# Moving the x_df difference and the mj_lo remainder from GpSimd to VectorE in the projection phase

A Trainium2 kernel in raw Bass, reviewed for correctness before it was run.

## The reference

~~~python
import numpy as np
import jax
import jax.numpy as jnp
def _softmax(x, axis=-1):
    return jax.nn.softmax(x, axis=axis)
def _gelu(x):
    return jax.nn.gelu(x, approximate=True)
def _silu(x):
    return jax.nn.silu(x)
def _sigmoid(x):
    return jax.nn.sigmoid(x)
def _layernorm(x, axis=-1, eps=1e-5):
    m = jnp.mean(x, axis=axis, keepdims=True)
    v = jnp.var(x, axis=axis, keepdims=True)
    return (x - m) / jnp.sqrt(v + eps)
def _scatter_add(tgt, idx, src, axis=0):
    return tgt.at[idx].add(src)
def _segment_sum(src, seg, n):
    return jax.ops.segment_sum(src, seg, n)
kernel_name = 'mk_adj_resnorm_d1_adj_512_8852c8'
def setup_inputs(seed: int = 0):
    np.random.seed(seed)
    _w = jnp.asarray
    def _rec_inputs():
        import jax
        import jax.numpy as jnp
        _gk = jax.random.key(seed)
        x = -0.000929 + 1 * jax.random.normal(jax.random.fold_in(_gk, 1), (8, 2048, 512), jnp.float32)
        _a = jax.random.bernoulli(jax.random.fold_in(_gk, 2), 0.0078125, (2048, 2048))
        adj = _a.astype(jnp.int32)
        return x, adj
    x, adj = _rec_inputs()
    def _L0_gnn_setup():
        import jax, jax.numpy as jnp
        import numpy as np
        B, K, DIN, DOUT = (32, 64, 512, 512)
        key = jax.random.key(seed)
        k1, k2, k3, k4 = jax.random.split(key, 4)
        x = jax.random.normal(k1, (B, K, DIN), dtype=jnp.float32)
        adj = jax.random.randint(k2, (K, K), 0, 2, dtype=jnp.int32)
        W = jax.random.normal(k3, (DOUT, 2 * DIN), dtype=jnp.float32) * 0.02
        b = jax.random.normal(k4, (DOUT,), dtype=jnp.float32) * 0.02
        return {'x': x, 'adj': adj, 'W': W, 'b': b}
    _L0_gnn_all = _L0_gnn_setup()
    _L0_gnn_in = {k: v for k, v in _L0_gnn_all.items() if k in ('W', 'b', )}
    del _L0_gnn_all
    return {
        "x": x,
        "adj": adj,
        "L0_gnn_W": _L0_gnn_in["W"],
        "L0_gnn_b": _L0_gnn_in["b"],
    }
def reference(x, adj, L0_gnn_W, L0_gnn_b):
    import jax
    import jax.numpy as jnp
    def _L0_gnn_ref(x, adj, W, b):
        import jax, jax.numpy as jnp
        import numpy as np
        B, K, DIN, DOUT = (32, 64, 512, 512)
        Din = x.shape[-1]
        Wi, Wj = (W[:, :Din], W[:, Din:])
        mi = jnp.einsum('bkd,od->bko', x, Wi)
        mj = jnp.einsum('bkd,od->bko', x, Wj)
        a = adj.astype(x.dtype)
        deg = a.sum(axis=1)
        out = deg[None, :, None] * (mi + b) + jnp.einsum('ij,bjo->bio', a, mj)
        return out
    x = _layernorm(x + _L0_gnn_ref(x, adj, L0_gnn_W, L0_gnn_b), axis=-1)
    return x
_drawn_inputs = setup_inputs
def setup_inputs(seed=0):
    import zlib
    import numpy as np
    out = dict(_drawn_inputs(seed))
    spreads = {}
    factors = {}
    for name, (base, spread) in spreads.items():
        noise = np.random.default_rng([zlib.crc32(name.encode()), seed]).standard_normal(out[name].shape)
        drawn = base * np.exp(spread * noise) if base else spread * noise
        out[name] = jnp.asarray(drawn.astype(out[name].dtype))
    for name, factor in factors.items():
        out[name] = (out[name] * factor).astype(out[name].dtype)
    return out
~~~

## The kernel before

This version passed the check below.

~~~python
import concourse.bass as bass
from concourse import mybir
from contextlib import ExitStack
def bass_adj_resnorm(nc, x, xt, adjt, wt, b, out):
    fp32 = mybir.dt.float32
    fp32r = mybir.dt.float32r
    bf16 = mybir.dt.bfloat16
    i32 = mybir.dt.int32
    u32 = mybir.dt.uint32
    i8 = mybir.dt.int8
    ALU = mybir.AluOpType
    ACT = mybir.ActivationFunctionType
    AX = mybir.AxisListType
    NB, N, D = x.shape
    DO = wt.shape[2]
    P = 128
    NT = N // P
    DK = D // P
    IB = N // DO
    TPB = DO // P
    GT = 4
    AB = 4
    NG = NT // GT
    NP = NT // 2
    TILES = NB * NT
    WARM_UP = 28
    NATIVE = 2
    LN = 7
    EPS = 1e-5
    HI_BITS = 0xFFFFF000
    S = 4096.0
    x_tiles = x.rearrange("b (t p) d -> (b t) p d", p=P)
    out_tiles = out.rearrange("b (t p) d -> (b t) p d", p=P)
    ctx = ExitStack()
    with ctx:
        def sb(name, shape, dt):
            return ctx.enter_context(nc.sbuf_tensor(name, shape, dt))
        def pb(name):
            return ctx.enter_context(nc.psum_tensor(name, [P, 512], fp32))
        def sem(name):
            return ctx.enter_context(nc.semaphore(name))
        mi_dram = nc.dram_tensor("mi_dram", [TILES, P, DO], fp32, kind="Internal").ap()
        adjT8 = sb("adjT8", [P, NT, N], i8)
        adjT = [sb(f"adjT{s}", [P, NT, P], fp32r) for s in range(2)]
        mj_hi = sb("mj_hi", [P, NT, DO], fp32r)
        mj_lo = sb("mj_lo", [P, NT, DO], fp32r)
        W_hi = sb("W_hi", [P, 2 * DK, DO], fp32r)
        W_lo = sb("W_lo", [P, 2 * DK, DO], fp32r)
        W_df = sb("W_df", [P, 2 * DK, DO], fp32r)
        x_raw = [sb(f"x_raw{s}", [P, D], fp32) for s in range(2)]
        x_top = sb("x_top", [P, D], fp32)
        x_hi = [sb(f"x_hi{s}", [P, D], fp32r) for s in range(2)]
        x_lo = [sb(f"x_lo{s}", [P, D], fp32r) for s in range(2)]
        x_df = [sb(f"x_df{s}", [P, D], fp32r) for s in range(2)]
        cross = [sb(f"cross{h}", [P, DO], fp32) for h in range(2)]
        mj = sb("mj", [P, DO], fp32)
        mi = sb("mi", [P, DO], fp32)
        mi_in = [sb(f"mi_in{s}", [P, DO], fp32) for s in range(2)]
        r = [sb(f"r{s}", [P, D], fp32) for s in range(GT)]
        adj_in = [sb(f"adj_in{s}", [P, DO], i32) for s in range(AB)]
        deg_part = [sb(f"deg_part{s}", [P, DO], fp32r) for s in range(2)]
        bias = sb("bias", [P, DO], fp32)
        deg = sb("deg", [P, NT], fp32)
        ones = sb("ones", [P, 2], fp32r)
        warm = sb("warm", [P, P], bf16)
        stats = sb("stats", [P, 6], fp32)
        mean_var = sb("mean_var", [P, 2], fp32)
        var_eps = sb("var_eps", [P, 1], fp32)
        std = sb("std", [P, 1], fp32)
        inv0 = sb("inv0", [P, 1], fp32)
        newton = sb("newton", [P, 2], fp32)
        inv_std = sb("inv_std", [P, 1], fp32)
        main_ps = [pb(f"main_ps{h}") for h in range(2)]
        cross_ps = [pb(f"cross_ps{h}") for h in range(2)]
        agg_ps = [pb(f"agg_ps{s}") for s in range(2)]
        deg_ps = pb("deg_ps")
        w_stage = [r[0], r[1], r[2], r[3], mi_in[0], mi_in[1], x_top, mi]
        scratch = [adjT8[:, 2 * q:2 * q + 2, N // 2:N].bitcast(fp32) for q in range(NT // 2)]
        w_top = scratch
        x_first = [adj_in[2][:, :].bitcast(fp32), adj_in[3][:, :].bitcast(fp32)]
        def halves(ap):
            return ap.rearrange("p (a d) -> p a d", a=2)
        w_loaded = [sem(f"w_loaded{c}") for c in range(2 * DK)]
        w_top_ready = sem("w_top_ready")
        w_hi_ready = sem("w_hi_ready")
        w_lo_ready = sem("w_lo_ready")
        w_ready = sem("w_ready")
        x_first_loaded = [sem(f"x_first_loaded{s}") for s in range(NATIVE)]
        b_loaded = sem("b_loaded")
        x_loaded = [sem(f"x_loaded{s}") for s in range(2)]
        x_top_ready = sem("x_top_ready")
        x_rest_ready = sem("x_rest_ready")
        x_parts_ready = sem("x_parts_ready")
        x_df_ready = sem("x_df_ready")
        cross_done = sem("cross_done")
        cross_ready = sem("cross_ready")
        main_done = sem("main_done")
        mj_ready = sem("mj_ready")
        mj_hi_ready = sem("mj_hi_ready")
        mj_lo_ready = sem("mj_lo_ready")
        mi_ready = sem("mi_ready")
        mi_stored = sem("mi_stored")
        mi_loaded = [sem(f"mi_loaded{s}") for s in range(2)]
        r_loaded = [sem(f"r_loaded{s}") for s in range(GT)]
        adj_loaded = [sem(f"adj_loaded{s}") for s in range(AB)]
        adj_cast = sem("adj_cast")
        deg_part_ready = sem("deg_part_ready")
        deg_in_psum = sem("deg_in_psum")
        deg_ready = sem("deg_ready")
        adjT_ready = sem("adjT_ready")
        zeroed = sem("zeroed")
        mib_ready = sem("mib_ready")
        res_ready = sem("res_ready")
        agg_done = sem("agg_done")
        sum_ready = sem("sum_ready")
        ln_step = sem("ln_step")
        std_ready = sem("std_ready")
        norm_ready = sem("norm_ready")
        out_stored = [sem(f"out_stored{s}") for s in range(GT)]
        block = ctx.enter_context(nc.Block())
        CHUNKS = IB * NT
        PROJ_CHUNKS = [0, 0, 2, 2, 2, 2, 2, 2, 2, 2, 2, 2, 2, 2, 2, 2]
        AGG_CHUNKS = [4, 3, 3, 3, 3, 4, 4, 4, 4, 4, 0, 0, 0, 0, 0, 0]
        def proj_chunks(t):
            first = sum(PROJ_CHUNKS[:t])
            return range(first, first + PROJ_CHUNKS[t])
        def agg_chunks(i):
            first = sum(PROJ_CHUNKS) + sum(AGG_CHUNKS[:i])
            return range(first, first + AGG_CHUNKS[i])
        def over_batches(eng, batch):
            batch(0)
            with eng.Fori(1, NB - 1) as bt:
                batch(bt)
            batch(NB - 1)
        def over_groups(eng, zero, final, group):
            if zero:
                for g in range(NG):
                    group(g)
            elif final:
                with eng.Fori(0, NG - 1) as g:
                    group(g)
                group(NG - 1)
            else:
                with eng.Fori(0, NG) as g:
                    group(g)
        def known(*v):
            return all(isinstance(a, int) for a in v)
        @block.sync
        def _(sp):
            def load_chunk(c):
                if c >= AB:
                    sp.wait_ge(adj_cast, c - AB + 1)
                    sp.wait_ge(deg_part_ready, c - AB + 1)
                sp.dma_start(adj_in[c % AB][:, :], adjt[c // NT, c % NT]).then_inc(adj_loaded[c % AB], 16)
            def store_mi(n):
                sp.wait_ge(mi_ready, n + 1)
                sp.dma_start(mi_dram[n], mi[:, :]).then_inc(mi_stored, 16)
            sp.dma_start(x_first[0], xt[0]).then_inc(x_first_loaded[0], 16)
            for c in range(DK, 2 * DK):
                sp.dma_start(w_stage[c][:, :], wt[c]).then_inc(w_loaded[c], 16)
            sp.dma_start(x_first[1], xt[1]).then_inc(x_first_loaded[1], 16)
            for c in range(DK):
                sp.dma_start(w_stage[c][:, :], wt[c]).then_inc(w_loaded[c], 16)
            for s in range(2):
                sp.dma_start(x_raw[s][:, :], xt[NATIVE + s]).then_inc(x_loaded[s], 16)
            sp.dma_start(bias[:, :], b.partition_broadcast(P)).then_inc(b_loaded, 16)
            for c in range(2):
                load_chunk(c)
            for n in range(NATIVE):
                sp.wait_ge(main_done, NATIVE + n + 1)
                load_chunk(2 + n)
                store_mi(n)
            def load_mi(m, u):
                sp.dma_start(mi_in[u % 2][:, :], mi_dram[m]).then_inc(mi_loaded[u % 2], 16)
            def load_r(m, u):
                sp.dma_start(r[u][:, :], x_tiles[m]).then_inc(r_loaded[u], 16)
            def batch(bt):
                zero = known(bt) and bt == 0
                base = NT * bt
                def proj(g):
                    for u in range(GT):
                        if zero and GT * g + u < NATIVE:
                            continue
                        if zero:
                            for c in proj_chunks(GT * g + u):
                                load_chunk(c + AB)
                        store_mi(base + GT * g + u)
                over_groups(sp, zero, False, proj)
                sp.wait_ge(mi_stored, 16 * (base + 2))
                for u in range(2):
                    load_mi(base + u, u)
                for u in range(GT - 1):
                    if not zero:
                        sp.wait_ge(out_stored[u], 16 * NG * bt)
                    load_r(base + u, u)
                def agg(g):
                    for u in range(GT):
                        i = GT * g + u
                        m = base + i
                        begin = known(g) and g == 0
                        ending = known(g) and g == NG - 1
                        if begin and u == 0:
                            sp.wait_ge(mi_stored, 16 * (base + NT))
                        if not (ending and u >= GT - 2):
                            sp.wait_ge(res_ready, m + 1)
                            load_mi(m + 2, u)
                        if not (ending and u >= 1):
                            if not (zero and begin and u == 0):
                                sp.wait_ge(out_stored[(u + 3) % GT], 16 * (NG * bt + g + (u + 3) // GT))
                            load_r(m + 3, (u + 3) % GT)
                        if zero:
                            for c in agg_chunks(i):
                                if c + AB < CHUNKS:
                                    load_chunk(c + AB)
                        sp.wait_ge(norm_ready, m + 1)
                        sp.dma_start(out_tiles[m], r[u][:, :]).then_inc(out_stored[u], 16)
                agg(0)
                if zero:
                    for g in range(1, NG - 1):
                        agg(g)
                else:
                    with sp.Fori(1, NG - 1) as g:
                        agg(g)
                agg(NG - 1)
            over_batches(sp, batch)
            for u in range(GT):
                sp.wait_ge(out_stored[u], 16 * NG * NB)
        @block.gpsimd
        def _(pool):
            pool.memset(warm[:, :], 0.0).then_inc(zeroed, 1)
            pool.memset(ones[:, :].bitcast(fp32), 1.0).then_inc(zeroed, 1)
            def difference(n, s):
                pool.wait_ge(x_parts_ready, 2 * (n - NATIVE) + 2)
                pool.tensor_tensor(x_df[s][:, :], x_top[:, :], x_lo[s][:, :].bitcast(fp32),
                                   ALU.subtract).then_inc(x_df_ready, 1)
            def rest_of_mj(n, t):
                pool.wait_ge(mj_hi_ready, n + 1)
                pool.tensor_tensor(mj_lo[:, bass.ds(t, 1), :].rearrange("p t d -> p (t d)"), mj[:, :],
                                   mj_hi[:, bass.ds(t, 1), :].rearrange("p t d -> p (t d)").bitcast(fp32),
                                   ALU.subtract).then_inc(mj_lo_ready, 1)
            def add_bias(m, u, turn):
                pool.wait_ge(mi_loaded[u % 2], turn)
                pool.tensor_tensor(mi_in[u % 2][:, :], mi_in[u % 2][:, :], bias[:, :], ALU.add).then_inc(mib_ready, 1)
            difference(NATIVE, 0)
            def batch(bt):
                zero = known(bt) and bt == 0
                final = known(bt) and bt == NB - 1
                def proj(g):
                    for u in range(GT):
                        if zero and GT * g + u < NATIVE:
                            continue
                        n = NT * bt + GT * g + u
                        if not (final and known(g) and g == NG - 1 and u == GT - 1):
                            difference(n + 1, (u + 1) % 2)
                        rest_of_mj(n, GT * g + u)
                over_groups(pool, zero, final, proj)
                if zero:
                    pool.wait_ge(b_loaded, 16)
                with pool.Fori(0, NP) as k:
                    for u in range(2):
                        add_bias(NT * bt + 2 * k + u, u, 16 * (NP * bt + k + 1))
            over_batches(pool, batch)
        @block.tensor
        def _(pe):
            def project_native(n, h):
                into = main_ps[h] if n == 0 else cross_ps[h]
                if h == 0:
                    pe.wait_ge(x_first_loaded[n], 16)
                for k in range(DK):
                    c = (1 - h) * DK + k
                    if n == 0:
                        pe.wait_ge(w_loaded[c], 16)
                    last = nc.tensor.matmul(into[:, :], x_first[n][:, k * P:(k + 1) * P], w_stage[c][:, :],
                                            start=(k == 0), stop=(k == DK - 1))
                last.then_inc(main_done, 1)
            def project(n, s, h, first):
                half = 1 - h
                if first:
                    pe.wait_ge(w_ready, (h + 1) * DK)
                if h == 0:
                    pe.wait_ge(x_df_ready, n - NATIVE + 1)
                if first:
                    pe.wait_ge(mj_ready if h == 0 else mi_ready, NATIVE)
                else:
                    pe.wait_ge(cross_ready, 2 * (n - NATIVE) - 1 + h)
                for k in range(DK):
                    last = nc.tensor.matmul(cross_ps[h][:, :], x_df[s][:, k * P:(k + 1) * P],
                                            W_df[:, half * DK + k, :], start=(k == 0), stop=(k == DK - 1))
                last.then_inc(cross_done, 1)
                if first:
                    pe.wait_ge(w_hi_ready, (h + 1) * DK)
                    pe.wait_ge(w_lo_ready, (h + 1) * DK)
                pe.wait_ge(mj_ready if h == 0 else mi_ready, n)
                for k in range(DK):
                    nc.tensor.matmul(main_ps[h][:, :], x_hi[s][:, k * P:(k + 1) * P],
                                     W_hi[:, half * DK + k, :], start=(k == 0), stop=False)
                    last = nc.tensor.matmul(main_ps[h][:, :], x_lo[s][:, k * P:(k + 1) * P],
                                            W_lo[:, half * DK + k, :], start=False, stop=(k == DK - 1))
                last.then_inc(main_done, 1)
            def degrees(q):
                pe.wait_ge(deg_part_ready, NT * (q + 1))
                for t in range(TPB):
                    last = nc.tensor.matmul(deg_ps[:, 2 * t:2 * t + 2], deg_part[q % 2][:, t * P:(t + 1) * P], ones[:, :],
                                            start=True, stop=True)
                last.then_inc(deg_in_psum, 1)
            def aggregate(bt, i, s, first, wait_free):
                m = NT * bt + i
                if wait_free:
                    pe.wait_ge(sum_ready, m - 1)
                pe.wait_ge(adjT_ready, m + 1)
                if first:
                    pe.wait_ge(mj_lo_ready, NT * bt + NT - 1 - NATIVE)
                for j in range(NT):
                    if first and j == NT - 1:
                        pe.wait_ge(mj_lo_ready, NT * bt + NT - NATIVE)
                    for part in (mj_hi, mj_lo):
                        last = nc.tensor.matmul(agg_ps[s][:, :], adjT[s][:, j, :], part[:, j, :],
                                                start=(j == 0 and part is mj_hi),
                                                stop=(j == NT - 1 and part is mj_lo))
                last.then_inc(agg_done, 1)
            def batch(bt):
                zero = known(bt) and bt == 0
                final = known(bt) and bt == NB - 1
                def proj(g):
                    for u in range(GT):
                        if zero and GT * g + u < NATIVE:
                            continue
                        n = NT * bt + GT * g + u
                        for h in range(2):
                            project(n, u % 2, h, zero and GT * g + u == NATIVE)
                            if zero and g == 2 and u == 3 and h == 0:
                                degrees(0)
                over_groups(pe, zero, False, proj)
                if zero:
                    for i in range(NT):
                        if i == 2:
                            degrees(1)
                        if i == 7:
                            degrees(2)
                        if i == 11:
                            degrees(3)
                        aggregate(0, i, i % 2, i == 0, i >= 2)
                else:
                    for i in range(2):
                        aggregate(bt, i, i, i == 0, True)
                    with pe.Fori(1, NP) as k:
                        for i in range(2):
                            aggregate(bt, 2 * k + i, i, False, True)
            pe.wait_ge(zeroed, 2)
            with pe.Fori(0, WARM_UP // 4) as _:
                for _ in range(4):
                    nc.tensor.matmul(agg_ps[0][:, 0:P], warm[:, :], warm[:, :], start=True, stop=True)
            for h in range(2):
                for n in range(NATIVE):
                    project_native(n, h)
            over_batches(pe, batch)
        @block.scalar
        def _(act):
            def copy_w_hi(c, order):
                act.wait_ge(w_top_ready, order + 1)
                nc.scalar.activation(halves(W_hi[:, c, :]), w_top[order], ACT.Copy).then_inc(w_hi_ready, 1)
            def native_mj_hi(n):
                act.wait_ge(main_done, n + 1)
                nc.scalar.activation(mj_hi[:, n, :], (main_ps if n == 0 else cross_ps)[0][:, :],
                                     ACT.Copy).then_inc(mj_hi_ready, 1)
            def native_mi(n):
                act.wait_ge(main_done, NATIVE + n + 1)
                if n:
                    act.wait_ge(mi_stored, 16 * n)
                nc.scalar.activation(mi[:, :], (main_ps if n == 0 else cross_ps)[1][:, :],
                                     ACT.Copy).then_inc(mi_ready, 1)
            def parts(n, s):
                act.wait_ge(x_top_ready, n - NATIVE + 1)
                if not (known(n) and n < NATIVE + 2):
                    act.wait_ge(main_done, 2 * n - 2)
                nc.scalar.activation(x_hi[s][:, :], x_top[:, :], ACT.Copy).then_inc(x_parts_ready, 1)
                act.wait_ge(x_rest_ready, n - NATIVE + 1)
                nc.scalar.activation(x_lo[s][:, :], x_raw[s][:, :], ACT.Copy, scale=S).then_inc(x_parts_ready, 1)
            def load_x(n, s):
                act.wait_ge(x_parts_ready, 2 * (n - NATIVE) - 2)
                act.dma_start(x_raw[s][:, :], xt[n]).then_inc(x_loaded[s], 16)
            def take_cross(n, h):
                act.wait_ge(cross_done, 2 * (n - NATIVE) + 1 + h)
                act.wait_ge(mj_ready if h == 0 else mi_ready, n)
                nc.scalar.activation(cross[h][:, :], cross_ps[h][:, :], ACT.Copy).then_inc(cross_ready, 1)
            def top_of_mj(n, t):
                act.wait_ge(mj_ready, n + 1)
                nc.scalar.activation(mj_hi[:, bass.ds(t, 1), :].rearrange("p t d -> p (t d)"), mj[:, :],
                                     ACT.Copy).then_inc(mj_hi_ready, 1)
            def cast_chunk(c):
                s = c % AB
                act.wait_ge(adj_loaded[s], 16 * (c // AB + 1))
                q, j = c // NT, c % NT
                nc.scalar.activation(adjT8[:, j, q * DO:(q + 1) * DO], adj_in[s][:, :], ACT.Copy).then_inc(adj_cast, 1)
            def widen(i, s, chunks):
                if chunks is not None:
                    act.wait_ge(adj_cast, chunks)
                nc.scalar.activation(adjT[s][:, :, :], adjT8[:, :, bass.ds(i * P, P)], ACT.Copy).then_inc(adjT_ready, 1)
            def root(m):
                act.wait_ge(ln_step, LN * m + 3)
                nc.scalar.activation(std[:, :], var_eps[:, :], ACT.Sqrt).then_inc(std_ready, 1)
            for order in range(DK):
                copy_w_hi(DK + order, order)
            native_mj_hi(0)
            copy_w_hi(0, DK)
            native_mj_hi(1)
            parts(NATIVE, 0)
            load_x(NATIVE + 2, 0)
            native_mi(0)
            for order in range(1, DK):
                copy_w_hi(order, DK + order)
            native_mi(1)
            def batch(bt):
                zero = known(bt) and bt == 0
                final = known(bt) and bt == NB - 1
                def proj(g):
                    last_group = known(g) and g == NG - 1
                    for u in range(GT):
                        t = GT * g + u
                        n = NT * bt + t
                        if zero and t < NATIVE:
                            continue
                        if not (final and last_group and u == GT - 1):
                            parts(n + 1, (u + 1) % 2)
                        take_cross(n, 0)
                        if not (final and last_group and u >= GT - 3):
                            load_x(n + 3, (u + 1) % 2)
                        if zero:
                            for c in proj_chunks(t)[:-1]:
                                cast_chunk(c)
                        take_cross(n, 1)
                        top_of_mj(n, t)
                        if zero:
                            cast_chunk(proj_chunks(t)[-1])
                        if last_group and u in (0, 2):
                            widen(u // 2, u // 2, NT if zero else None)
                over_groups(act, zero, True, proj)
                if zero:
                    for i in range(NT):
                        for c in agg_chunks(i):
                            cast_chunk(c)
                        if i < NT - 2:
                            act.wait_ge(agg_done, i + 1)
                            widen(i + 2, i % 2, NT * ((i + 2) // TPB + 1))
                        root(i)
                else:
                    with act.Fori(0, NP - 1) as k:
                        for i in range(2):
                            m = NT * bt + 2 * k + i
                            act.wait_ge(agg_done, m + 1)
                            widen(2 * k + i + 2, i, None)
                            root(m)
                    for i in range(2):
                        root(NT * bt + NT - 2 + i)
            over_batches(act, batch)
        @block.vector
        def _(dve):
            def split_w(c, order):
                top = w_top[order]
                dve.wait_ge(w_loaded[c], 16)
                nc.vector.tensor_scalar(top.bitcast(u32), halves(w_stage[c][:, :]).bitcast(u32),
                                        HI_BITS, None, ALU.bitwise_and).then_inc(w_top_ready, 1)
                dve.wait_ge(w_top_ready, order + 1)
                nc.vector.tensor_tensor(halves(W_lo[:, c, :]), halves(w_stage[c][:, :]), top,
                                        ALU.subtract).then_inc(w_lo_ready, 1)
                dve.wait_ge(w_lo_ready, order + 1)
                nc.vector.scalar_tensor_tensor(halves(W_df[:, c, :]), top, 1.0 / S,
                                               halves(W_lo[:, c, :]).bitcast(fp32),
                                               ALU.mult, ALU.subtract).then_inc(w_ready, 1)
            def native_mj_lo(n):
                dve.wait_ge(main_done, n + 1)
                dve.wait_ge(mj_hi_ready, n + 1)
                nc.vector.tensor_tensor(mj_lo[:, n, :], (main_ps if n == 0 else cross_ps)[0][:, :],
                                        mj_hi[:, n, :].bitcast(fp32), ALU.subtract).then_inc(mj_ready, 1)
            def split_x(n, s, turn):
                dve.wait_ge(x_loaded[s], turn)
                if not (known(n) and n == NATIVE):
                    dve.wait_ge(x_parts_ready, 2 * (n - NATIVE))
                    dve.wait_ge(x_df_ready, n - NATIVE)
                nc.vector.tensor_scalar(x_top[:, :].bitcast(u32), x_raw[s][:, :].bitcast(u32),
                                        HI_BITS, None, ALU.bitwise_and).then_inc(x_top_ready, 1)
                dve.wait_ge(x_top_ready, n - NATIVE + 1)
                nc.vector.tensor_tensor(x_raw[s][:, :], x_raw[s][:, :], x_top[:, :],
                                        ALU.subtract).then_inc(x_rest_ready, 1)
            def combine_mj(n):
                dve.wait_ge(main_done, 2 * n + 1)
                dve.wait_ge(cross_ready, 2 * (n - NATIVE) + 1)
                if not (known(n) and n == NATIVE):
                    dve.wait_ge(mj_lo_ready, n - NATIVE)
                nc.vector.scalar_tensor_tensor(mj[:, :], main_ps[0][:, :], 1.0 + 1.0 / S, cross[0][:, :],
                                               ALU.mult, ALU.subtract).then_inc(mj_ready, 1)
            def combine_mi(n):
                dve.wait_ge(main_done, 2 * n + 2)
                dve.wait_ge(cross_ready, 2 * (n - NATIVE) + 2)
                dve.wait_ge(mi_stored, 16 * n)
                nc.vector.scalar_tensor_tensor(mi[:, :], main_ps[1][:, :], 1.0 + 1.0 / S, cross[1][:, :],
                                               ALU.mult, ALU.subtract).then_inc(mi_ready, 1)
            def count_chunk(c):
                s = c % AB
                dve.wait_ge(adj_loaded[s], 16 * (c // AB + 1))
                q = c // NT
                part = deg_part[q % 2]
                if c % NT == 0:
                    if q >= 2:
                        dve.wait_ge(deg_in_psum, q - 1)
                    nc.vector.tensor_copy(part[:, :], adj_in[s][:, :]).then_inc(deg_part_ready, 1)
                else:
                    dve.wait_ge(deg_part_ready, c)
                    nc.vector.tensor_tensor(part[:, :], part[:, :].bitcast(fp32), adj_in[s][:, :],
                                            ALU.add).then_inc(deg_part_ready, 1)
            def take_degrees(q):
                dve.wait_ge(deg_in_psum, q + 1)
                nc.vector.tensor_copy(deg[:, q * TPB:(q + 1) * TPB],
                                      deg_ps[:, 0:2 * TPB].rearrange("p (t c) -> p t c", c=2)[:, :, 0]
                                      ).then_inc(deg_ready, 1)
            def residual(m, i, u, turn):
                dve.wait_ge(mib_ready, m + 1)
                dve.wait_ge(r_loaded[u], turn)
                if known(m) and m < NT:
                    dve.wait_ge(deg_ready, m // TPB + 1)
                nc.vector.scalar_tensor_tensor(r[u][:, :], mi_in[u % 2][:, :], deg[:, bass.ds(i, 1)], r[u][:, :],
                                               ALU.mult, ALU.add).then_inc(res_ready, 1)
            def normalise(m, u, s):
                dve.wait_ge(res_ready, m + 1)
                dve.wait_ge(agg_done, m + 1)
                nc.vector.tensor_tensor(r[u][:, :], agg_ps[s][:, :], r[u][:, :], ALU.add).then_inc(sum_ready, 1)
                dve.drain()
                nc.vector.bn_stats(stats[:, :], r[u][:, :]).then_inc(ln_step, 1)
                dve.drain()
                nc.vector.bn_aggr(mean_var[:, :], stats[:, :]).then_inc(ln_step, 1)
                dve.wait_ge(ln_step, LN * m + 2)
                nc.vector.tensor_scalar_add(var_eps[:, :], mean_var[:, 1:2], EPS).then_inc(ln_step, 1)
                dve.wait_ge(std_ready, m + 1)
                nc.vector.reciprocal(inv0[:, :], std[:, :]).then_inc(ln_step, 1)
                dve.wait_ge(ln_step, LN * m + 4)
                nc.vector.scalar_tensor_tensor(newton[:, 0:1], inv0[:, :], var_eps[:, :], inv0[:, :],
                                               ALU.mult, ALU.mult).then_inc(ln_step, 1)
                dve.wait_ge(ln_step, LN * m + 5)
                nc.vector.tensor_scalar(newton[:, 1:2], newton[:, 0:1], -0.5, 1.5,
                                        ALU.mult, ALU.add).then_inc(ln_step, 1)
                dve.wait_ge(ln_step, LN * m + 6)
                nc.vector.tensor_tensor(inv_std[:, :], inv0[:, :], newton[:, 1:2], ALU.mult).then_inc(ln_step, 1)
                dve.wait_ge(ln_step, LN * m + 7)
                nc.vector.tensor_scalar(r[u][:, :], r[u][:, :], mean_var[:, 0:1], inv_std[:, :],
                                        ALU.subtract, ALU.mult).then_inc(norm_ready, 1)
            for order in range(DK):
                split_w(DK + order, order)
            native_mj_lo(0)
            split_w(0, DK)
            native_mj_lo(1)
            split_x(NATIVE, 0, 16)
            for order in range(1, DK):
                split_w(order, DK + order)
            split_x(NATIVE + 1, 1, 16)
            def batch(bt):
                zero = known(bt) and bt == 0
                final = known(bt) and bt == NB - 1
                def proj(g):
                    for u in range(GT):
                        t = GT * g + u
                        n = NT * bt + t
                        if zero and t < NATIVE:
                            continue
                        combine_mj(n)
                        if not (final and known(g) and g == NG - 1 and u >= GT - 2):
                            split_x(n + 2, u % 2, 16 * (NP * bt + 2 * g + u // 2 + 1))
                        if zero:
                            for c in proj_chunks(t)[:-1]:
                                count_chunk(c)
                        combine_mi(n)
                        if zero:
                            count_chunk(proj_chunks(t)[-1])
                        if zero and g == 3 and u == 1:
                            take_degrees(0)
                over_groups(dve, zero, final, proj)
                base = NT * bt
                residual(base, 0, 0, 16 * (NG * bt + 1))
                def agg(g):
                    for u in range(GT):
                        i = GT * g + u
                        m = base + i
                        if zero:
                            for c in agg_chunks(i):
                                count_chunk(c)
                            if i == 2:
                                take_degrees(1)
                            if i == 7:
                                take_degrees(2)
                            if i == 11:
                                take_degrees(3)
                        ending = known(g) and g == NG - 1 and u == GT - 1
                        if not ending:
                            residual(m + 1, i + 1, (u + 1) % GT, 16 * (NG * bt + g + 1 + (u + 1) // GT))
                        normalise(m, u, u % 2)
                if zero:
                    for g in range(NG):
                        agg(g)
                else:
                    with dve.Fori(0, NG - 1) as g:
                        agg(g)
                    agg(NG - 1)
            over_batches(dve, batch)
def kernel(**inputs):
    import numpy as _np
    import concourse.bacc as _bacc
    from concourse import mybir as _mybir
    from concourse.bass_utils import run_bass_kernel_spmd as _run
    x = _np.asarray(inputs["x"])
    adj = _np.asarray(inputs["adj"])
    w = _np.asarray(inputs["L0_gnn_W"])
    nb, n, d = x.shape
    do = w.shape[0]
    p = 128
    laid = {
        "x": x,
        "xt": x.reshape(nb * n // p, p, d // p, p).transpose(0, 3, 2, 1).reshape(nb * n // p, p, d),
        "adjt": adj.reshape(n // do, do, n // p, p).transpose(0, 2, 3, 1),
        "wt": w.reshape(do, 2 * d // p, p).transpose(1, 2, 0),
        "b": _np.asarray(inputs["L0_gnn_b"]),
    }
    nc = _bacc.Bacc("TRN2", target_bir_lowering=False, num_devices=1, dynamic_dma_scratch_size=4096)
    arrays, args = {}, []
    for name in ("x", "xt", "adjt", "wt", "b"):
        a = _np.ascontiguousarray(laid[name])
        arrays[f"in_{name}"] = a
        args.append(nc.dram_tensor(f"in_{name}", a.shape, _mybir.dt.from_np(a.dtype), kind="ExternalInput").ap())
    args.append(nc.dram_tensor("out_0", x.shape, _mybir.dt.float32, kind="ExternalOutput").ap())
    bass_adj_resnorm(nc, *args)
    r = _run(nc, [arrays], core_ids=[0])
    return r.results[0]["out_0"]
~~~

## The change

The change takes the two elementwise subtractions of each projection tile off GpSimd, which leaves that engine only its two opening memsets and the bias additions. VectorE now builds `x_df` inside `split_x`, as `x_top - S * rest`, straight from the in-place remainder in `x_raw`, so it no longer waits for ScalarE's `x_lo`. It also computes `mj_lo` after `combine_mj`. Semaphore waits are added on TensorE, on ScalarE's load queue and on VectorE to replace the ordering that the GpSimd step used to carry.

~~~diff
--- before.py
+++ after.py
@@ -228,33 +228,13 @@
         @block.gpsimd
         def _(pool):
             pool.memset(warm[:, :], 0.0).then_inc(zeroed, 1)
             pool.memset(ones[:, :].bitcast(fp32), 1.0).then_inc(zeroed, 1)
-            def difference(n, s):
-                pool.wait_ge(x_parts_ready, 2 * (n - NATIVE) + 2)
-                pool.tensor_tensor(x_df[s][:, :], x_top[:, :], x_lo[s][:, :].bitcast(fp32),
-                                   ALU.subtract).then_inc(x_df_ready, 1)
-            def rest_of_mj(n, t):
-                pool.wait_ge(mj_hi_ready, n + 1)
-                pool.tensor_tensor(mj_lo[:, bass.ds(t, 1), :].rearrange("p t d -> p (t d)"), mj[:, :],
-                                   mj_hi[:, bass.ds(t, 1), :].rearrange("p t d -> p (t d)").bitcast(fp32),
-                                   ALU.subtract).then_inc(mj_lo_ready, 1)
             def add_bias(m, u, turn):
                 pool.wait_ge(mi_loaded[u % 2], turn)
                 pool.tensor_tensor(mi_in[u % 2][:, :], mi_in[u % 2][:, :], bias[:, :], ALU.add).then_inc(mib_ready, 1)
-            difference(NATIVE, 0)
             def batch(bt):
                 zero = known(bt) and bt == 0
-                final = known(bt) and bt == NB - 1
-                def proj(g):
-                    for u in range(GT):
-                        if zero and GT * g + u < NATIVE:
-                            continue
-                        n = NT * bt + GT * g + u
-                        if not (final and known(g) and g == NG - 1 and u == GT - 1):
-                            difference(n + 1, (u + 1) % 2)
-                        rest_of_mj(n, GT * g + u)
-                over_groups(pool, zero, final, proj)
                 if zero:
                     pool.wait_ge(b_loaded, 16)
                 with pool.Fori(0, NP) as k:
                     for u in range(2):
@@ -289,8 +269,10 @@
                 last.then_inc(cross_done, 1)
                 if first:
                     pe.wait_ge(w_hi_ready, (h + 1) * DK)
                     pe.wait_ge(w_lo_ready, (h + 1) * DK)
+                if h == 0:
+                    pe.wait_ge(x_parts_ready, 2 * (n - NATIVE) + 2)
                 pe.wait_ge(mj_ready if h == 0 else mi_ready, n)
                 for k in range(DK):
                     nc.tensor.matmul(main_ps[h][:, :], x_hi[s][:, k * P:(k + 1) * P],
                                      W_hi[:, half * DK + k, :], start=(k == 0), stop=False)
@@ -377,8 +359,9 @@
                 act.wait_ge(x_rest_ready, n - NATIVE + 1)
                 nc.scalar.activation(x_lo[s][:, :], x_raw[s][:, :], ACT.Copy, scale=S).then_inc(x_parts_ready, 1)
             def load_x(n, s):
                 act.wait_ge(x_parts_ready, 2 * (n - NATIVE) - 2)
+                act.wait_ge(x_df_ready, n - NATIVE - 1)
                 act.dma_start(x_raw[s][:, :], xt[n]).then_inc(x_loaded[s], 16)
             def take_cross(n, h):
                 act.wait_ge(cross_done, 2 * (n - NATIVE) + 1 + h)
                 act.wait_ge(mj_ready if h == 0 else mi_ready, n)
@@ -481,8 +464,18 @@
                                         HI_BITS, None, ALU.bitwise_and).then_inc(x_top_ready, 1)
                 dve.wait_ge(x_top_ready, n - NATIVE + 1)
                 nc.vector.tensor_tensor(x_raw[s][:, :], x_raw[s][:, :], x_top[:, :],
                                         ALU.subtract).then_inc(x_rest_ready, 1)
+                dve.wait_ge(x_rest_ready, n - NATIVE + 1)
+                if not (known(n) and n < NATIVE + 2):
+                    dve.wait_ge(cross_done, 2 * (n - NATIVE) - 2)
+                nc.vector.scalar_tensor_tensor(x_df[s][:, :], x_raw[s][:, :], -S, x_top[:, :],
+                                               ALU.mult, ALU.add).then_inc(x_df_ready, 1)
+            def rest_of_mj(n, t):
+                dve.wait_ge(mj_hi_ready, n + 1)
+                nc.vector.tensor_tensor(mj_lo[:, bass.ds(t, 1), :].rearrange("p t d -> p (t d)"), mj[:, :],
+                                        mj_hi[:, bass.ds(t, 1), :].rearrange("p t d -> p (t d)").bitcast(fp32),
+                                        ALU.subtract).then_inc(mj_lo_ready, 1)
             def combine_mj(n):
                 dve.wait_ge(main_done, 2 * n + 1)
                 dve.wait_ge(cross_ready, 2 * (n - NATIVE) + 1)
                 if not (known(n) and n == NATIVE):
@@ -563,8 +556,9 @@
                             continue
                         combine_mj(n)
                         if not (final and known(g) and g == NG - 1 and u >= GT - 2):
                             split_x(n + 2, u % 2, 16 * (NP * bt + 2 * g + u // 2 + 1))
+                        rest_of_mj(n, t)
                         if zero:
                             for c in proj_chunks(t)[:-1]:
                                 count_chunk(c)
                         combine_mi(n)
~~~

## The check

The check is the build for the chip, then a run in the instruction-level simulator with its race detector on. The run must end, and the outputs must be finite and agree with the reference within bounds. The ways it can end:

A. it passes
B. a data race: two accesses to the same memory (SBUF, PSUM or DRAM) that nothing orders, a PSUM bank conflict among them
C. a semaphore race: a wait that different increments can meet, or an increment or clear that is not ordered with a wait and can change what the wait sees
D. deadlock or hang: instructions wait on each other for ever, whether the build finds the cycle, the simulator stops, or the run times out
E. NaN or inf turns up in an output or on the way
F. wrong values: finite, but they differ from the reference by more than the check allows
G. a read of memory that was never written or still holds another tile's data, or an access out of bounds
H. the build refuses the kernel: no space, an operand or instruction that the hardware rules do not allow, or a check of the builder such as low-precision accumulation
I. the chip stops the program with an error

## The review, before the run

N below is NATIVE = 2. Tiles n run from 2 to 127.

**x_raw.** It gains a reader: VectorE's `x_df` op for tile n. The next writer is the DMA for tile n+2. `load_x(n)` now has `act.wait_ge(x_df_ready, n - NATIVE - 1)`, which is the count after tile n-2. The old `x_parts_ready` wait covers ScalarE's read. For n = 4 the values are 1 and 2, both met by tile 2. Closed.

**x_top.** `split_x(n)` overwrites it after `x_parts_ready >= 2(n-N)` and `x_df_ready >= n-N`. Both readers of tile n-1 are therefore finished. The same-engine read after write is covered by the waits on `x_top_ready` and `x_rest_ready`.

**x_df[s].** The last reader is TensorE's cross product of tile n-2, both halves. `cross_done` is 2(n-2-N)+2 = 2(n-N)-2 after it, exactly the new wait. The guard skips n = 2 and 3, the first uses of the two slots.

**x_hi and x_lo.** TensorE used to learn of these through `x_df_ready`, because GpSimd waited on `x_parts_ready`. That implication is gone. The new `pe.wait_ge(x_parts_ready, 2 * (n - NATIVE) + 2)` sits before the first main product, and h = 1 follows in program order. ScalarE's overwrite still waits for `main_done >= 2n-2`.

**mj, mj_hi, mj_lo.** `rest_of_mj(n)` waits for `mj_hi_ready >= n+1`. ScalarE raises that after `mj_ready >= n+1`, so VectorE's own write of `mj` is also ordered. `combine_mj(n+1)` waits for `mj_lo_ready >= n+1-N`. Overwriting `mj_lo` in a later batch follows all sixteen `normalise` calls, each of which waits on `agg_done`. `aggregate` still sees 14 increments in batch 0 and 16 per batch after it.

**Deadlock, the place deserving the least trust.** VectorE's order in tile n is `combine_mj(n)`, `split_x(n+2)`, `rest_of_mj(n)`, `combine_mi(n)`.
- `split_x(n+2)` needs `cross_done >= 2(n-N)+2`, the h = 1 cross product of tile n. That needs the h = 0 main product, `mj_ready >= n`, and `cross_ready >= 2(n-N)`. The last traces back to `combine_mi(n-2)`. None of these lies later in VectorE's order.
- It also needs `parts(n+1)`, the first ScalarE step of tile n, which uses `split_x(n+1)` from VectorE's tile n-1.
- `rest_of_mj(n)` needs `top_of_mj(n)`. Ahead of that, ScalarE runs `load_x(n+3)`, which needs `x_df` of n+1 from VectorE's tile n-1. It also runs `take_cross(n, 1)`, which needs `mi_ready >= n` from `combine_mi(n-1)`.
- In batch 0, ScalarE casts chunk 2(t-2) before `top_of_mj`, while VectorE counts that chunk only after `rest_of_mj`. The cast needs only the load. That load waited on chunk 2(t-4), counted in tile t-2. Four slots give two tiles of slack, so there is no cycle.
- `degrees(0)` at t = 11 needs 16 counts, which tile 9 completes.

**Prologue and tail.** ScalarE's `load_x(4)` needs `x_df_ready >= 1`, raised by `split_x(2)`, which has no cross-product wait. `x_top` is also `w_stage[6]`. VectorE passed `native_mj_lo(1)` and its `main_done` wait before writing it. In the final batch every loaded tile is split once, and every split now raises `x_df_ready` once.

**Numerics.** `(x_raw * -S) + x_top` equals the old `x_top - x_lo`, since multiplying by 4096 is exact and the remainder has at most 12 significant bits. The output is still written as `float32r`. `main*(1+1/S) - cross` still expands to the full product.

**Build.** The `scalar_tensor_tensor` form and the `float32r` output match `W_df`. The `bass.ds(t, 1)` views match those ScalarE already uses. All operands start at partition 0 and are in SBUF.

**GpSimd.** `add_bias` keeps its own `mi_loaded` waits and needed nothing from the removed work.

Chances: A 91%, B 3%, C 1%, D 2%, E 0.5%, F 1%, G 0.5%, H 1%, I 0%.

Forecast: A

## The result

The version passed the check. It also gave the right result on a Trainium2 chip.

## An earlier try

An earlier version of this change failed with a data race:

~~~text
RaceCondition: Single-core race (core 0)
WRITE(x_raw0) without proper synchronization with prior op READ(x_raw0) which is DVE instruction #20, but this WRITE is only synchronized with DVE instructions through #19. The current op is SDMA packets on HWDGE queue of Activation (qActDynamicHW) engines 0,1,2,3,4,5,6,7,8,9,10,11,12,13,14,15 (#0 on engine 0).
Prior Instruction I-3733 : DVE TensorScalarPtr wait:S[x_rest_ready]>=1 out=[dt.float32r@x_df0_set:[[512, 128], [1, 512]]] in=[dt.float32@x_raw0_set:[[512, 128], [1, 512]], -4096, dt.float32@x_top_set:[[512, 128], [1, 512]]] op0=AluOpType.mult reverse0=False op1=AluOpType.add reverse1=False apply_transpose=False is_tensor_scalar_addr=False is_scalar_tensor_tensor=True is_tensor_tensor_scan=False negate_second_output=False  update:S[x_df_ready]++1
Current Instruction I-2607 : ACT DMACopy wait:S[x_parts_ready]>=2 out=[dt.float32@x_raw0_set:[[512, 128], [1, 512]]] in=[dt.float32@in_xt_set+262144:[[512, 128], [1, 512]]] queue=qActDynamicHW mode=Copy oob_is_err=True cce_op=AluOpType.bypass single_packet=False ant_dge_precooked=True  update:S[x_loaded0]+=16
~~~

From that version to this one:

~~~diff
--- before.py
+++ after.py
@@ -270,6 +270,8 @@
                 if first:
                     pe.wait_ge(w_hi_ready, (h + 1) * DK)
                     pe.wait_ge(w_lo_ready, (h + 1) * DK)
+                if h == 0:
+                    pe.wait_ge(x_parts_ready, 2 * (n - NATIVE) + 2)
                 pe.wait_ge(mj_ready if h == 0 else mi_ready, n)
                 for k in range(DK):
                     nc.tensor.matmul(main_ps[h][:, :], x_hi[s][:, k * P:(k + 1) * P],
@@ -358,6 +360,7 @@
                 nc.scalar.activation(x_lo[s][:, :], x_raw[s][:, :], ACT.Copy, scale=S).then_inc(x_parts_ready, 1)
             def load_x(n, s):
                 act.wait_ge(x_parts_ready, 2 * (n - NATIVE) - 2)
+                act.wait_ge(x_df_ready, n - NATIVE - 1)
                 act.dma_start(x_raw[s][:, :], xt[n]).then_inc(x_loaded[s], 16)
             def take_cross(n, h):
                 act.wait_ge(cross_done, 2 * (n - NATIVE) + 1 + h)
@@ -457,13 +460,14 @@
                 if not (known(n) and n == NATIVE):
                     dve.wait_ge(x_parts_ready, 2 * (n - NATIVE))
                     dve.wait_ge(x_df_ready, n - NATIVE)
-                    dve.wait_ge(cross_done, 2 * (n - NATIVE) - 2)
                 nc.vector.tensor_scalar(x_top[:, :].bitcast(u32), x_raw[s][:, :].bitcast(u32),
                                         HI_BITS, None, ALU.bitwise_and).then_inc(x_top_ready, 1)
                 dve.wait_ge(x_top_ready, n - NATIVE + 1)
                 nc.vector.tensor_tensor(x_raw[s][:, :], x_raw[s][:, :], x_top[:, :],
                                         ALU.subtract).then_inc(x_rest_ready, 1)
                 dve.wait_ge(x_rest_ready, n - NATIVE + 1)
+                if not (known(n) and n < NATIVE + 2):
+                    dve.wait_ge(cross_done, 2 * (n - NATIVE) - 2)
                 nc.vector.scalar_tensor_tensor(x_df[s][:, :], x_raw[s][:, :], -S, x_top[:, :],
                                                ALU.mult, ALU.add).then_inc(x_df_ready, 1)
             def rest_of_mj(n, t):
~~~

## Which parts matter

Each of these was run through the same check:

- the change without its part at lines 232 to 240 (from `def difference(n, s):`) of the kernel before: passed the check
- the change without its part at lines 293 to 293 (from `pe.wait_ge(mj_ready if h == 0 else mi_ready, n)`) of the kernel before: failed with a data race ("RaceCondition: Single-core race (core 0) / READ(x_hi0) without proper synchronization with prior op WRITE(x_hi0) which is Activation instruction #8, but this READ is only synchronized with Activation instructions through #7. / Prior Instruction I-2603 : ACT Activation wait:S[x_top_ready]>=1 out=[dt.float32r@x_hi0_set:[[512, 128], [1, 512]]] in=[dt.float32@x_top_set:[[512, 128], [1, 512]], 0, 1, 0] func=ActivationFunctionType.Copy  update:S[x_parts_ready]++1")

## Why

The hand-offs that the GpSimd step used to carry, and the new read of `x_raw`, are each ordered by a wait. The earlier try and one run with a part left out each show what happens when such a wait is missing.

**x_raw before the reload.** The new `x_df` operation reads `x_raw[s]` on VectorE, so the DMA in `load_x` must wait for it.
- The old wait, `act.wait_ge(x_parts_ready, 2 * (n - NATIVE) - 2)`, covers ScalarE's read but not this one.
- The earlier try had only that wait and raced. Its DMA waits for `x_parts_ready` >= 2, which gives n = 4, and its source offset 262144 is 4 * 128 * 512.
- The unordered read is VectorE #20. The prologue has twelve `split_w` operations, one `native_mj_lo`, three more `split_w`, one more `native_mj_lo`, then the three of `split_x(2)`. Number 20 is therefore the `x_df` operation of tile 2.
- ScalarE's `x_lo` waits for `x_rest_ready`, which #19 raises, so that chain ends one instruction short.
- `act.wait_ge(x_df_ready, n - NATIVE - 1)` asks for 1 at n = 4, which is that very increment. A threshold one lower would be 0 there and would order nothing (not run).

**x_hi and x_lo before TensorE.** Earlier, `x_df_ready` implied `x_parts_ready`, because GpSimd waited for both parts before subtracting. VectorE's `x_df` for tile n does not wait for ScalarE's parts of tile n, so the implication is gone.
- Without `pe.wait_ge(x_parts_ready, 2 * (n - NATIVE) + 2)` the run raced on `x_hi0`. The unordered write is ScalarE #8, the `x_hi` copy of `parts(2)`.
- TensorE was ordered only through #7. In ScalarE's prologue that is `native_mj_hi(1)`, which TensorE can know of through VectorE's `mj_ready`.
- The wait stands under `if h == 0:`. The second half follows it in TensorE's program order.

**x_df before it is overwritten.** The old order also came through `x_parts_ready`: `parts(n)` waits for `main_done` 2n-2, which is all of tile n-2.
- In the new code `split_x(n)` follows `combine_mj(n-2)`, which proves only the h = 0 half of tile n-2 finished. The h = 1 cross product may still be reading.
- `dve.wait_ge(cross_done, 2 * (n - NATIVE) - 2)` counts both halves of tile n-2. One less would omit h = 1 (not run).
- The earlier try had this wait before the `x_top` write. Both places precede the `x_df` write on VectorE, so the move is not shown to be needed.

**mj and mj_lo.** `rest_of_mj` waits for `mj_hi_ready` n+1, and `combine_mj(n+1)` waits for `mj_lo_ready`. Across batches, VectorE has passed the `agg_done` waits of `normalise` before it writes `mj_lo` again.

**Numbers.** `x_top` keeps 12 significant bits and the remainder at most 12, which the factor 4096 lifts to the same bit positions, so `x_top - S * rest` is exact and equals the old value. Computing `S * rest - x_top` instead would flip the sign of the cross product (not run).

**What stays open.** The run that kept `def difference` and `def rest_of_mj` on GpSimd restored definitions that nothing calls. It says nothing about ordering. No run removes the `cross_done` wait, the `x_df_ready` wait before `x_top`, or the place of `rest_of_mj`. The earlier try's report shows one race only. That try also lacked the TensorE wait.

## On a chip

A simulator pass leaves open whether the chip's engine timing exposes an ordering that the race detector did not model; one correct chip run is reported here, which does not cover every timing. The Trainium skill's VectorE page reports that a same-engine read after write can be stale on trn2 without a semaphore. The code closes that case for `x_df` with `dve.wait_ge(x_rest_ready, n - NATIVE + 1)`.

## The review in hindsight

The forecast was right. Two steps decided it, and both match the evidence.

For `x_raw` the review said "It gains a reader", gave the values at n = 4 as 1 and 2, and tied the new wait to tile n-2. That is the race of the earlier try, tile for tile. For `x_hi` and `x_lo` it said "That implication is gone" and pointed to the new TensorE wait. The run without that wait failed on exactly that access.

Its `x_df` count, 2(n-N)-2 for both halves of tile n-2, is also correct, though it did not say why `combine_mj(n-2)` alone would be too weak.

One ranking is open to question. It gave the deadlock chain the least trust, while both failures shown are data races: one at a new reader that the DMA's wait left out, one at a transitive order that the move removed. The deadlock trace itself was sound, and closing it was needed to forecast a pass.

## What to carry to other kernels

When work moves from one engine to another, list what each semaphore used to imply through the old engine's own waits, and restate every implication that the new engine does not provide. A step that now reads a different source buffer must be ordered before that buffer's next writer, a DMA issued from a third engine included. Check the count at the first use and at the first reuse of the slot, since both races above appear at the first tile concerned.
